# A change to a kernel

A Trainium2 kernel in Tile. Each change is traced through the code before it is run; then its result is given, and at the end why.

## The kernel

This version passes the check below. Parts that the changes do not touch are left out, as marked.

~~~python
from contextlib import ExitStack
import concourse.bass as bass
import concourse.tile as tile
from concourse import mybir
from concourse.masks import make_identity
from concourse._compat import with_exitstack
F32 = mybir.dt.float32
BF = mybir.dt.bfloat16
I32 = mybir.dt.int32
AF = mybir.ActivationFunctionType
ALU = mybir.AluOpType
AX = mybir.AxisListType
PSUM = bass.MemoryType.PSUM
DRAM = bass.MemoryType.DRAM
EPS = 1e-5
def split_edges(n_edges):
    for p in range(128, 0, -1):
        if n_edges % p == 0:
            return p, n_edges // p
@with_exitstack
def general_path(
    ctx: ExitStack,
# ... lines 23 to 34 left out
):
    nc = tc.nc
    P = 128
    N, D = x.shape
    E, A = edge_attr.shape
    L, R = weights.shape[:2]
    NT = (N + P - 1) // P
    NP = NT * P
    K = R * NP
    HI = K // P
    NLAST = N - (NT - 1) * P
    EP, ET = split_edges(E)
    S = P - 1
    T = 4 * ((E // S + 1 + 3) // 4)
    ROWS = T * S + 1
    A1 = A + 1
    W = A + 3
    PAD = float(K + 1)
    DC = D // P
    NB = (R + 1) * DC
    const = ctx.enter_context(tc.tile_pool(name="const", bufs=1))
    dram = ctx.enter_context(tc.tile_pool(name="dram", bufs=1, space=DRAM))
    table = dram.tile([ROWS, W], F32, name="table")
    attr_t = dram.tile([A1, T * P], F32, name="attr_t")
    sums = dram.tile([K, D], F32, name="sums")
    x_mid = [dram.tile([N, D], F32, name=f"x_mid{l}") for l in range(L - 1)]
    def unordered(ins, group, reason):
        tc.declare_no_dep(ins.ins, group=group, reason=reason)
        tc.add_to_no_dep_group(group, ins.ins)
    def after_all(ins, earlier):
        for e in earlier:
            tc.add_manual_dep(ins.ins, e.ins.name, mybir.DependencyInfo(
                mybir.DependencyClass.Sync, mybir.DependencyReason.DATA))
    ident = const.tile([P, P], F32, name="ident")
    make_identity(nc, ident)
    ident_b = const.tile([P, P], BF, name="ident_b")
    nc.vector.tensor_copy(ident_b, ident)
    iota_f = const.tile([P, P], F32, name="iota_f")
    nc.gpsimd.iota(iota_f, pattern=[[1, P]], base=0, channel_multiplier=0,
                   allow_small_or_imprecise_dtypes=True)
    rel = const.tile([P, P], F32, name="rel")
    nc.gpsimd.iota(rel, pattern=[[1, P]], base=0, channel_multiplier=-1,
                   allow_small_or_imprecise_dtypes=True)
    row_f = const.tile([P, 1], F32, name="row_f")
    nc.gpsimd.iota(row_f, pattern=[[1, 1]], base=0, channel_multiplier=1,
                   allow_small_or_imprecise_dtypes=True)
    before = const.tile([P, P], F32, name="before")
    nc.vector.tensor_scalar(before, rel, 0.0, None, op0=ALU.is_gt)
    after = const.tile([P, P], F32, name="after")
    nc.vector.tensor_scalar(after, rel, 0.0, None, op0=ALU.is_lt)
    shift = const.tile([P, P], F32, name="shift")
    nc.vector.tensor_scalar(shift, rel, 1.0, None, op0=ALU.is_equal)
    ones = const.tile([P, P], F32, name="ones")
    nc.vector.memset(ones, 1.0)
    b_sb = const.tile([1, L, D], F32, name="b_sb")
    nc.scalar.dma_start(b_sb, biases[None, :, :])
    ew_sb = const.tile([A1, D], F32, name="ew_sb")
    nc.scalar.dma_start(ew_sb[:A, :], edge_w)
    nc.scalar.dma_start(ew_sb[A:A1, :], edge_b[None, :])
    x0 = const.tile([P, NT, D], F32, name="x0")
# ... lines 95 to 99 left out
    inv = const.tile([P, HI], F32, name="inv")
    src_i = const.tile([P, T], I32, name="src_i")
    seg = const.tile([P, T], F32, name="seg")
    row_i = const.tile([P, T], I32, name="row_i")
    GA = 8
    with tc.tile_pool(name="keys", bufs=1) as keys, tc.tile_pool(name="hot", bufs=3) as hot, \
            tc.tile_pool(name="hist", bufs=1, space=PSUM) as hist_p:
        zero = keys.tile([P, 2048], F32, name="zero")
# ... lines 108 to 114 left out
        pad = keys.tile([P, W], F32, name="pad")
# ... lines 116 to 121 left out
        dst_i = keys.tile([EP, ET], I32, name="dst_i")
        nc.sync.dma_start(dst_i, dst.rearrange("(p t) -> p t", p=EP))
        typ_i = keys.tile([EP, ET], I32, name="typ_i")
        nc.sync.dma_start(typ_i, edge_type.rearrange("(p t) -> p t", p=EP))
        src_e = keys.tile([EP, ET], I32, name="src_e")
        nc.sync.dma_start(src_e, src.rearrange("(p t) -> p t", p=EP))
        lo_i = keys.tile([EP, ET], I32, name="lo_i")
        nc.vector.tensor_scalar(lo_i, dst_i, P - 1, None, op0=ALU.bitwise_and)
        hi_i = keys.tile([EP, ET], I32, name="hi_i")
        nc.vector.tensor_scalar(hi_i, dst_i, 7, None, op0=ALU.arith_shift_right)
        lo = keys.tile([EP, ET], BF, name="lo")
        nc.vector.tensor_copy(lo, lo_i)
        hi = keys.tile([EP, ET], BF, name="hi")
        nc.vector.scalar_tensor_tensor(hi, typ_i, float(NT), hi_i, op0=ALU.mult, op1=ALU.add)
        meta = keys.tile([EP, ET, 3], F32, name="meta")
        nc.vector.memset(meta[:, :, 0], 1.0)
        key = keys.tile([EP, ET], F32, name="key")
# ... lines 139 to 141 left out
        iota_b = keys.tile([P, HI if HI > P else P], BF, name="iota_b")
        nc.gpsimd.iota(iota_b, pattern=[[1, iota_b.shape[1]]], base=0, channel_multiplier=0,
                       allow_small_or_imprecise_dtypes=True)
        before_b = keys.tile([P, P], BF, name="before_b")
        nc.vector.tensor_copy(before_b, before)
        def one_hots(t0, g):
            oh_lo = hot.tile([EP, GA, P], BF, name="oh_lo")
            nc.vector.tensor_tensor(oh_lo[:, :g], iota_b[:EP, None, :P].to_broadcast([EP, g, P]),
                                    lo[:, t0:t0 + g, None].to_broadcast([EP, g, P]), op=ALU.is_equal)
            oh_hi = hot.tile([EP, GA, HI], BF, name="oh_hi")
            nc.vector.tensor_tensor(oh_hi[:, :g], iota_b[:EP, None, :HI].to_broadcast([EP, g, HI]),
                                    hi[:, t0:t0 + g, None].to_broadcast([EP, g, HI]), op=ALU.is_equal)
            return oh_lo, oh_hi
        count_p = hist_p.tile([P, HI], F32, name="count_p")
# ... lines 156 to 161 left out
        count = keys.tile([P, HI], F32, name="count")
        nc.vector.tensor_copy(count, count_p)
        least1 = keys.tile([P, HI], F32, name="least1")
        nc.vector.tensor_scalar(least1, count, 1.0, None, op0=ALU.max)
        nc.vector.reciprocal(inv, least1)
        run_a = keys.tile([P, HI], F32, name="run_a")
        run_b = keys.tile([P, HI], F32, name="run_b")
# ... lines 169 to 175 left out
        first_p = hist_p.tile([P, HI], F32, name="first_p")
        nc.tensor.matmul(first_p, before, count, start=True, stop=False)
        nc.tensor.matmul(first_p, ones, cur, start=False, stop=True)
        first = keys.tile([P, HI], F32, name="first")
        nc.vector.tensor_copy(first, first_p)
        used_p = hist_p.tile([P, HI], F32, name="used_p")
        nc.tensor.matmul(used_p, ident, first, start=True, stop=False, skip_group_check=True)
        place = keys.tile([EP, ET], F32, name="place")
        puts = []
        place_i = keys.tile([EP, ET], I32, name="place_i")
        with tc.tile_pool(name="rank", bufs=3) as rank, \
                tc.tile_pool(name="rank_p", bufs=2, space=PSUM) as rank_p:
            for t0 in range(0, ET, GA):
                g = min(GA, ET - t0)
                rec = rank.tile([EP, GA, W], F32, name="rec", bufs=4)
# ... lines 191 to 194 left out
                for h0 in range(0, g, 4):
                    h = min(4, g - h0)
                    row_p = rank_p.tile([P, 4, P], F32, name="row_p")
# ... lines 198 to 201 left out
                    lo_t = rank.tile([P, 4, P], F32, name="lo_t")
                    nc.vector.tensor_scalar(lo_t[:, :h, :EP], row_p[:, :h, :EP], row_f, None,
                                            op0=ALU.is_equal)
                    same = rank.tile([EP, 4, P], BF, name="same")
# ... lines 206 to 210 left out
                    for i0 in range(0, h, 2):
                        n = min(2, h - i0)
                        at_p = rank_p.tile([EP, 2, HI], F32, name="at_p")
                        for i in range(i0, i0 + n):
                            used = rank.tile([P, HI], F32, name="used", bufs=4)
                            nc.scalar.activation(used, used_p, AF.Copy)
                            j = h0 + i
                            nc.tensor.matmul(used_p, oh_lo[:, j, :], oh_hi[:, j, :], start=False,
                                             stop=(t0 + j == ET - 1), skip_group_check=True)
                            nc.tensor.matmul(at_p[:, i - i0, :], lo_t[:, i, :EP], used,
                                             start=True, stop=False)
                            nc.tensor.matmul(at_p[:, i - i0, :], same[:, i, :EP], oh_hi[:, j, :],
                                             start=False, stop=True)
                        mine = rank.tile([EP, 2, HI], F32, name="mine")
# ... lines 225 to 235 left out
    with tc.tile_pool(name="prep1", bufs=1) as prep1, tc.tile_pool(name="prep", bufs=3) as prep, \
            tc.tile_pool(name="prep_p", bufs=2, space=PSUM) as prep_p:
        key1 = prep1.tile([P, T], F32, name="key1")
        for t0 in range(0, T, GA):
            g = min(GA, T - t0)
            rec = prep.tile([P, GA, W], F32, name="rec_s")
# ... lines 242 to 246 left out
            turned = prep.tile([A1, GA, P], F32, name="turned")
            for h0 in range(0, g, 4):
                h = min(4, g - h0)
                turn_p = prep_p.tile([A1, 4, P], F32, name="turn_p")
# ... lines 251 to 255 left out
        begins = prep1.tile([P, T, 2], F32, name="begins")
        for c0 in range(0, T, 512):
            c1 = min(T, c0 + 512)
            prev_p = prep_p.tile([P, 512], F32, name="prev_p")
# ... lines 260 to 262 left out
            seg_p = prep_p.tile([P, 512], F32, name="prev_p")
# ... lines 264 to 266 left out
        nowhere = prep1.tile([P, 1], F32, name="nowhere")
        nc.vector.tensor_scalar(nowhere, row_f, PAD, None, op0=ALU.add)
        minus = prep1.tile([P, 1], F32, name="minus")
        nc.vector.tensor_scalar(minus, nowhere, 1.0, -1.0, op0=ALU.add, op1=ALU.mult)
        done = prep1.tile([P, 1], F32, name="done")
        nc.vector.tensor_scalar(done, row_f, 0.0, None, op0=ALU.is_gt)
        for c0 in range(0, T, 200):
            c1 = min(T, c0 + 200)
            to_p = prep_p.tile([P, 200, 2], F32, name="to_p")
            for t0 in range(c0, c1, 4):
                h = min(4, c1 - t0)
                oh = prep.tile([P, 4, P], F32, name="oh_seg")
# ... lines 279 to 283 left out
            to = prep.tile([P, 200, 2], F32, name="to")
            nc.vector.tensor_copy(to[:, :c1 - c0], to_p[:, :c1 - c0])
            row_s = prep.tile([P, 200], F32, name="row_s")
# ... lines 287 to 290 left out
    state = ctx.enter_context(tc.tile_pool(name="state", bufs=1))
    x_sb = state.tile([P, NT, D], F32, name="x_sb")
    edge = ctx.enter_context(tc.tile_pool(name="edge", bufs=3))
    wpool = ctx.enter_context(tc.tile_pool(name="wpool", bufs=1))
    node = ctx.enter_context(tc.tile_pool(name="node", bufs=1))
    eps = const.tile([P, 1], F32, name="eps")
    nc.vector.memset(eps, EPS)
    def edge_phase(l, x_rows, readers):
        with tc.tile_pool(name=f"edge_p{l}", bufs=3, space=PSUM) as edge_p:
            last, puts = None, []
            for t0 in range(0, T, 2):
                if t0 % GA == 0:
                    g = min(GA, T - t0)
                    at = edge.tile([A1, GA, P], F32, name="at", bufs=2)
                    nc.sync.dma_start(at[:, :g, :].rearrange("a g p -> a (g p)"),
                                      attr_t[:, t0 * P:(t0 + g) * P])
                xs = edge.tile([P, 2, D], F32, name="xs", bufs=2)
                ew_p = edge_p.tile([P, 2, D], F32, name="ew_p")
# ... lines 309 to 314 left out
                oh = edge.tile([P, 2, P], F32, name="oh")
                nc.vector.tensor_tensor(oh, iota_f[:, None, :].to_broadcast([P, 2, P]),
                                        seg[:, t0:t0 + 2, None].to_broadcast([P, 2, P]), op=ALU.is_equal)
                prod = edge.tile([P, 2, D], F32, name="prod", bufs=2)
                nc.vector.tensor_mul(prod, ew_p, xs)
                msg = edge.tile([P, 2, D], F32, name="msg", bufs=2)
                nc.scalar.activation(msg, prod, AF.Relu)
                sum_p = edge_p.tile([P, 2, D], F32, name="sum_p")
                for i in range(2):
                    if last is None:
                        nc.vector.memset(msg[0:1, 0, :], 0.0)
                    else:
# ... lines 327 to 329 left out
                res = edge.tile([P, 2, D], F32, name="res", bufs=2)
# ... lines 331 to 340 left out
    def load_weights(l):
        w_sb = wpool.tile([P, NB, D], F32, name="w_sb")
        nc.scalar.dma_start(w_sb[:, :R * DC, :], weights[l].rearrange("r (c p) e -> p (r c) e", p=P))
        nc.scalar.dma_start(w_sb[:, R * DC:, :], roots[l].rearrange("(c p) e -> p c e", p=P))
        return w_sb
    def node_phase(l, w_sb, x_in, x_out, puts):
        loads = []
        rows = sums.rearrange("(r c p) d -> c p r d", r=R, p=P)
        with tc.tile_pool(name=f"node_p{l}", bufs=2, space=PSUM) as node_p:
            for c in range(NT):
                n = P if c < NT - 1 else NLAST
                h = node.tile([P, R, D], F32, name="h", bufs=2)
                loads.append(nc.sync.dma_start(h, rows[c]))
                after_all(loads[-1], puts)
                hs = node.tile([P, R, D], F32, name="hs")
                nc.vector.tensor_mul(hs, h, inv[:, c::NT, None].to_broadcast([P, R, D]))
                t_p = node_p.tile([P, NB, P], F32, name="t_p")
# ... lines 358 to 361 left out
                t_s = node.tile([P, NB, P], F32, name="t_s")
                nc.scalar.activation(t_s[:, :NB // 2], t_p[:, :NB // 2], AF.Copy)
                nc.vector.tensor_copy(t_s[:, NB // 2:], t_p[:, NB // 2:])
                o_p = node_p.tile([P, D], F32, name="o_p")
# ... lines 366 to 368 left out
                nc.vector.scalar_tensor_tensor(x_sb[:, c, :], o_p, 0.0, x_in[:, c, :],
                                               op0=ALU.max, op1=ALU.add)
                if x_out is not None:
                    nc.scalar.dma_start(x_out[c * P:c * P + n, :], x_sb[:n, c, :])
                    continue
                y = node.tile([P, D], F32, name="y")
                nc.vector.tensor_add(y, x_sb[:, c, :], x0[:, c, :])
                stats = node.tile([P, nc.vector.BN_STATS_DIM], F32, name="stats")
                nc.vector.bn_stats(stats, y)
                mv = node.tile([P, nc.vector.BN_AGGR_DIM], F32, name="mv")
                nc.vector.bn_aggr(mv, stats)
                std = node.tile([P, 1], F32, name="std")
                nc.scalar.activation(std, mv[:, 1:2], AF.Sqrt, bias=eps)
                rstd = node.tile([P, 1], F32, name="rstd")
                nc.vector.reciprocal(rstd, std)
                o_s = node.tile([P, D], F32, name="o_s", bufs=2)
# ... lines 385 to 393 left out
def ordered_path(ctx, tc, x, attr_laid, A, weights, roots, biases, edge_w, edge_b, out, src, src_i, seg, place_i, consts, x_root,
                 first_rows, node_i):
    nc = tc.nc
    P = 128
    N, D = x.shape
    E = src.shape[0]
    L, R = weights.shape[:2]
    NT = (N + P - 1) // P
    T = (E + P - 1) // P
    T -= T % -2
    U = T // 2
    assert OCT * A == P
    DC = D // P
    WK = R * WIN
    AHEAD = 9
    order, _, _, least, most = schedule(N, E, 1)
    span_of = {u: s for s in spans_of(N, E) for u in range(*s)}
    reach = []
    for u, (lo, hi) in enumerate(zip(least, most)):
        if u < order[0]:
            reach.append((ASIDE + lo, ASIDE + hi))
        elif lo // RING == hi // RING:
# ... lines 416 to 419 left out
    dram = ctx.enter_context(tc.tile_pool(name="dram_o", bufs=1, space=DRAM))
    x_mid = [dram.tile([N, D], F32, name=f"x_mid{l}") for l in range(L - 1)]
    big = ctx.enter_context(tc.tile_pool(name="big", bufs=1))
    ew_sb = big.tile([P, 2, D], F32, name="ew_sb")
    nc.vector.memset(ew_sb, 0.0)
    for j in range(OCT):
        nc.scalar.dma_start(ew_sb[j * A:(j + 1) * A, j % 2, :], edge_w)
    seed = big.tile([P, 2, D], F32, name="seed")
    for i in range(2):
        nc.scalar.dma_start(seed[:, i, :], edge_b[None, :].to_broadcast([P, D]))
    bias = big.tile([PARTS, 2, D], BF, name="bias")
    with tc.tile_pool(name="bias_s", bufs=1) as bias_s:
        left = bias_s.tile([P, D], F32, name="left")
        nc.scalar.dma_start(left, edge_b[None, :].to_broadcast([P, D]))
        row = bias_s.tile([P, 1], F32, name="row")
        nc.vector.tensor_copy(row, node_i)
        is_row = bias_s.tile([P, PARTS], F32, name="is_row")
        part = bias_s.tile([P, D], BF, name="part")
        rows_of = bias_s.tile([P, D], F32, name="rows_of")
# ... lines 439 to 446 left out
    x_all = big.tile([P, NT, D], F32, name="x_all")
    acc = big.tile([P, DC + 1, R, ASIDE + 2 * P + WIN], F32, name="acc")
    inv = big.tile([P, NT, R], F32, name="inv")
    zero = big.tile([P, 1], F32, name="zero_o")
    nc.vector.memset(zero, 0.0)
    eps = big.tile([P, 1], F32, name="eps")
    nc.vector.memset(eps, EPS)
    full_ones = big.tile([P, P], BF, name="full_ones")
# ... lines 455 to 464 left out
    came = big.tile([P, 2 * FIRST, P], F32, name="came")
    came_i = came.bitcast(I32)
    edge = ctx.enter_context(tc.tile_pool(name="edge", bufs=2))
    rows = ctx.enter_context(tc.tile_pool(name="rows", bufs=ROWS))
    wpool = ctx.enter_context(tc.tile_pool(name="wpool", bufs=1))
    o_pool = ctx.enter_context(tc.tile_pool(name="o_p", bufs=1, space=PSUM))
    r_pool = ctx.enter_context(tc.tile_pool(name="r_p", bufs=1, space=PSUM))
    at_groups = list(dict.fromkeys(u // GROUP for u in order))
    def first_of(p, n):
        return p == 0 or order[p - 1] // n != order[p] // n
    def last_of(p, n):
        return p == U - 1 or order[p + 1] // n != order[p] // n
    def opens(u):
        p = order.index(u)
        return p == 0 or span_of[order[p - 1]] != span_of[u]
    def closes(u):
        p = order.index(u)
        return p == U - 1 or span_of[order[p + 1]] != span_of[u]
    def load_x(c0):
        n = min(6, NT - 1 - c0)
        if n > 0:
            nc.scalar.dma_start(x_all[:, c0:c0 + n, :], x[c0 * P:(c0 + n) * P, :].rearrange("(c p) d -> p c d", p=P))
        if c0 + 6 >= NT - 1:
            last = N - (NT - 1) * P
            nc.scalar.dma_start(x_all[:last, NT - 1, :], x[N - last:, :])
    def load_root(l):
        r_sb = wpool.tile([P, DC, D], F32, name="r_sb")
        nc.sync.dma_start(r_sb, roots[l].rearrange("(c p) e -> p c e", p=P))
        b_sb = wpool.tile([P, D], F32, name="b_sb")
        nc.sync.dma_start(b_sb, biases[l:l + 1, :].to_broadcast([P, D]))
        return r_sb, b_sb
    def load_at(g):
        at = edge.tile([P, GROUP // 2, P], F32, name="at", bufs=3)
        nc.sync.dma_start(at.rearrange("p q e -> p (q e)"), attr_laid[g])
        return at
    def find_came():
        e = 2 * P * order[0]
        nc.scalar.dma_start(came_i.rearrange("p t e -> p (t e)"),
                            src[e:e + 2 * FIRST * P][None, :].to_broadcast([P, 2 * FIRST * P]))
        for t in range(2 * FIRST):
            nc.vector.tensor_scalar(came[:, t, :], came_i[:, t, :], node_i[:, 0:1], None, op0=ALU.is_equal)
    def layer(l, r_sb, b_sb, ats, early, pools):
        h_pool = pools.enter_context(tc.tile_pool(name="h_p", bufs=2, space=PSUM))
        ew_pool = pools.enter_context(tc.tile_pool(name="ew_p", bufs=OCT, space=PSUM))
        share = 2 if l > 0 else 1
        _, starts, moved, _, _ = schedule(N, E, share)
        taken, turns, added, banks = stages(N, E, share)
        by_step = lambda steps: {p: [s for s in steps if steps[s] == p] for p in set(steps.values())}
        take_at, turn_at, add_at = by_step(taken), by_step(turns), by_step(added)
        x_rows = x if l == 0 else x_mid[l - 1]
        w_sb = wpool.tile([P, R * DC, D], F32, name="w_sb")
        CH = DC + 1 if l == 0 else DC
        xs, ew_ps, ohs, h_ps, h_ss, o_ps, rs = {}, {}, {}, {}, {}, {}, {}
        x0s, mvs, oh_bs, t_ss, places = {}, {}, {}, {}, []
        r_next, ats_next, early_next = (None, None), {}, {}
        seen, h_bank = [0], {}
        def gather(u):
            p = order.index(u)
            if p < FIRST:
                xs[u // 2] = early[u // 2]
            else:
                if first_of(p, 2):
                    xs[u // 2] = room(rows, D)
                gather_pair(nc, xs[u // 2], x_rows, src_i, u)
        def pairs_of(q):
            return range(min(2, U - 2 * q))
        def seed_ew(q):
            for u in range(2 * q, 2 * q + len(pairs_of(q))):
                ew_ps[u] = ew_pool.tile([P, 2, D], F32, name="ew_p")
                if len(ew_ps) > OCT:
                    nc.scalar.activation(ew_ps[u], seed, AF.Copy)
        def make_ew(q):
            n = len(pairs_of(q))
            at = ats[2 * q // GROUP][:, q % (GROUP // 2), :]
            done = seen[0]
            seen[0] += n
            for k in range(max(0, min(n, OCT - done))):
                nc.tensor.matmul(ew_ps[2 * q + k].rearrange("p i d -> p (i d)"), full_ones[:PARTS, :],
                                 bias.rearrange("p i d -> p (i d)"), start=True, stop=False)
            for k in range(n):
                half = slice(k * 2 * A, (k + 1) * 2 * A)
                nc.tensor.matmul(ew_ps[2 * q + k].rearrange("p i d -> p (i d)"), at[half, :],
                                 ew_sb[half].rearrange("p i d -> p (i d)"), start=False, stop=True,
                                 skip_group_check=done + k >= OCT)
        def gather_early(p):
            u = order[p]
            if first_of(p, 2):
                early_next[u // 2] = room(rows, D)
            gather_pair(nc, early_next[u // 2], x_mid[l], src_i, u)
        def complete(q):
            for k in pairs_of(q):
                rest = (r_pool if k else o_pool).tile([P, 2, D], F32, name="r_p" if k else "o_p")
                for i in range(2):
                    nc.tensor.matmul(rest[:, i, :], came[:, 4 * q + 2 * k + i - 2 * order[0], :], x_all[:, 0, :],
                                     start=True, stop=True)
                nc.vector.tensor_add(xs[q][:, k], rest, xs[q][:, k])
        def weigh(q, pairs=None):
            pairs = pairs_of(q) if pairs is None else pairs
            for k in pairs:
                nc.vector.tensor_mul(xs[q][:, k], ew_ps[2 * q + k], xs[q][:, k])
            there = xs[q][:, pairs.start:pairs.stop]
            nc.scalar.activation(there, there, AF.Relu)
        def one_hot(q):
            ohs[q] = edge.tile([P, 4, WK], F32, name="oh", bufs=3)
            n = 2 * len(pairs_of(q))
            for t in range(n):
                nc.vector.tensor_scalar(ohs[q][:, t, :], iota_w, seg[:, 4 * q + t:4 * q + t + 1], None,
                                        op0=ALU.is_equal)
            if l == 0:
                oh_bs[q] = edge.tile([P, 4, WK], BF, name="oh_b", bufs=3)
                nc.scalar.activation(oh_bs[q][:, :n], ohs[q][:, :n], AF.Copy)
        def reduce(u):
            span = span_of[u]
            bank, part = banks[span]
            first = opens(u) and part == 0
            if first:
                h_bank[bank] = h_pool.tile([P, 4 * P], F32, name="h_p")
            if opens(u):
                h_ps[span] = h_bank[bank][:, part * D:] if share > 1 else h_bank[bank]
            h_p = h_ps[span]
            if turned(span):
                for i in range(2):
                    t = u % 2 * 2 + i
                    nc.tensor.matmul(h_p[:WK, :D], ohs[u // 2][:, t, :], xs[u // 2][:, u % 2, i, :],
                                     start=(i == 0 and first), stop=(i == 1 and closes(u)), skip_group_check=True)
                    if l == 0:
                        nc.tensor.matmul(h_p[:WK, D:D + 1], oh_bs[u // 2][:, t, :], full_ones[:, 0:1],
                                         start=False, stop=(i == 1 and closes(u)), skip_group_check=True)
                return
            for d in range(CH):
                for i in range(2):
                    nc.tensor.matmul(h_p[:, d * WK:(d + 1) * WK],
                                     xs[u // 2][:, u % 2, i, d * P:(d + 1) * P] if d < DC else full_ones,
                                     (ohs if d < DC else oh_bs)[u // 2][:, u % 2 * 2 + i, :],
                                     start=(i == 0 and d == 0 and first), stop=(i == 1 and closes(u)), skip_group_check=True)
        def take(span):
            n = D + 1 if l == 0 else D
            h_ss[span] = edge.tile([P, D + 1], F32, name="h_s", bufs=4)
            nc.scalar.activation(h_ss[span][:WK, :n], h_ps[span][:WK, :n], AF.Copy)
        def turn(span):
            for d in range(DC):
                nc.tensor.transpose(h_ps[span][:, d * WK:(d + 1) * WK], h_ss[span][:WK, d * P:(d + 1) * P], ident[:WK, :WK])
            if l == 0:
                nc.tensor.matmul(h_ps[span][:, DC * WK:(DC + 1) * WK], h_ss[span][:WK, D:D + 1].to_broadcast([WK, P]),
                                 ident[:WK, :WK], start=True, stop=True)
        def add(span):
            u = span[0]
            if places[:1] != [u // 8]:
                u0 = u // 8 * 8
                _, loaded = nc.values_load_multi_w_load_instructions(
                    place_i[0:1, u0:min(u0 + 8, U)], engines=[mybir.EngineType.DVE], min_val=0,
                    max_val=ASIDE + 2 * P - 1, skip_runtime_bounds_check_because="it is a place in acc")
                places[:] = [u // 8, *loaded]
            place = nc.s_assert_within(places[1 + u % 8], *reach[u],
                                       skip_runtime_bounds_check_because="it is a place in acc")
            there = acc[:, :CH, :, bass.ds(place, WIN)]
            nc.vector.tensor_tensor(there, h_ps[span][:, :CH * WK].rearrange("p (c r w) -> p c r w", c=CH, r=R), there, op=ALU.add)
        def root_turn(c):
            rs[c] = r_pool.tile([P, 2, DC * P], F32, name="r_p")
            for d in range(DC):
                nc.tensor.transpose(rs[c][:, 0, d * P:(d + 1) * P], x_all[:, c, d * P:(d + 1) * P], ident)
        def root_turned(c):
            t_ss[c] = edge.tile([P, DC, P], F32, name="t_s", bufs=1)
            nc.scalar.activation(t_ss[c], rs[c][:, 0, :], AF.Copy)
        def root_mul(c):
            for d in range(DC):
                nc.tensor.matmul(rs[c][:, 1, :], t_ss[c][:, d, :], r_sb[:, d, :], start=(d == 0), stop=(d == DC - 1))
        def root_keep(c):
            nc.vector.tensor_add(x_root[:, at_root[c], :], rs[c][:, 1, :], b_sb)
            if l == L - 1:
                nc.vector.tensor_add(x_all[:, c, :], x_all[:, c, :], x0s[c])
        def node_mul(c, part):
            n = min(P, N - c * P)
            slot = slot_of(c)
            o_p = o_ps[c, part] = (r_pool if part and c < 2 else o_pool).tile(
                [P, 2, D], F32, name="r_p" if part and c < 2 else "o_p")
            for j, r in enumerate(((0,), (1, 2))[part]):
                for d in range(DC):
                    nc.tensor.matmul(o_p[:n, j, :], acc[:, d, r, slot:slot + n], w_sb[:, r * DC + d, :],
                                     start=(d == 0), stop=(d == DC - 1))
            if l == 0 and part == 0:
                for r in range(R):
                    nc.tensor.transpose(o_p[:n, 1, r:r + 1], acc[0:1, DC, r, slot:slot + n], ident[0:1, 0:1])
        def slot_of(c):
            return c % (RING // P) * P if c > 1 else ASIDE + c * P
        def move():
            there = acc[:, :CH, :, ASIDE + P:ASIDE + 2 * P]
            nc.vector.tensor_add(there, there, acc[:, :CH, :, P:2 * P])
        def wrap():
            nc.vector.tensor_add(acc[:, :CH, :, :WIN], acc[:, :CH, :, :WIN], acc[:, :CH, :, RING:ASIDE])
        def clear(slot):
            nc.scalar.activation(acc[:, :CH, :, slot:slot + P],
                                 zero[:, :, None, None].to_broadcast([P, CH, R, P]), AF.Copy)
            if slot == 0:
                nc.scalar.activation(acc[:, :CH, :, RING:ASIDE], zero[:, :, None, None].to_broadcast([P, CH, R, WIN]),
                                     AF.Copy)
        def node_end(c, part):
            n = min(P, N - c * P)
            o_p = o_ps[c, part]
            if l == 0 and part == 0:
                nc.vector.tensor_scalar(inv[:n, c, :], o_p[:n, 1, :R], 1.0, None, op0=ALU.max)
                nc.vector.reciprocal(inv[:n, c, :], inv[:n, c, :])
            root = x_root[:n, at_root[c], :]
            for j, r in enumerate(((0,), (1, 2))[part]):
                nc.vector.scalar_tensor_tensor(root, o_p[:n, j, :], inv[:n, c, r:r + 1], root, op0=ALU.mult, op1=ALU.add)
            if part == 0:
                return
            nc.vector.scalar_tensor_tensor(x_all[:n, c, :], root, 0.0, x_all[:n, c, :], op0=ALU.max, op1=ALU.add)
            if l < L - 1:
                nc.sync.dma_start(x_mid[l][c * P:c * P + n, :], x_all[:n, c, :])
                return
            stats = edge.tile([P, nc.vector.BN_STATS_DIM], F32, name="stats")
            nc.vector.bn_stats(stats[:n], x_all[:n, c, :])
            mv = mvs[c] = edge.tile([P, nc.vector.BN_AGGR_DIM + 1], F32, name="mv")
            nc.vector.bn_aggr(mv[:n, :nc.vector.BN_AGGR_DIM], stats[:n])
        def deviate(c):
            n = min(P, N - c * P)
            nc.scalar.activation(mvs[c][:n, 2:3], mvs[c][:n, 1:2], AF.Sqrt, bias=eps[:n])
        def norm(c):
            n = min(P, N - c * P)
            mv = mvs[c]
            nc.vector.reciprocal(mv[:n, 1:2], mv[:n, 2:3])
            nc.vector.tensor_scalar(x_all[:n, c, :], x_all[:n, c, :], mv[:n, 0:1], mv[:n, 1:2],
                                    op0=ALU.subtract, op1=ALU.mult)
            nc.sync.dma_start(out[c * P:c * P + n, :], x_all[:n, c, :])
        def load_x0(c):
            n = min(P, N - c * P)
            x0s[c] = edge.tile([P, D], F32, name="x0", bufs=2)
            if n < P:
                nc.vector.memset(x0s[c], 0.0)
            nc.sync.dma_start(x0s[c][:n, :], x[c * P:c * P + n, :])
        node_at = {s: c for c, s in enumerate(starts)}
        turns_of = [node_at[s] for s in sorted(node_at)]
        at_root = {c: (j + 2 * FIRST) % ROOTS for j, c in enumerate(turns_of)}
        root_at = {}
        for j, c in enumerate(turns_of):
            step = max(3 + int((U - 110) * (1 - (1 - j / NT) ** 0.5)), max(root_at, default=-1) + 6)
            if j >= ROOTS:
                step = max(step, starts[turns_of[j - ROOTS]] + 5)
            assert step + 8 <= starts[c]
            root_at[step] = c
        for it in range(-11, max(starts) + 8):
            def pair(k):
                return order[it + k] if 0 <= it + k < U else None
            if pair(AHEAD) is not None:
                gather(pair(AHEAD))
            if l < L - 1 and 0 <= it + AHEAD - U < FIRST:
                gather_early(it + AHEAD - U)
            if l == 0 and it == 20:
                find_came()
            if pair(AHEAD) is not None and pair(AHEAD) // GROUP not in ats:
                ats[pair(AHEAD) // GROUP] = load_at(pair(AHEAD) // GROUP)
            if l == 0 and it >= -4 and (it + 4) % 20 == 0 and (it + 4) // 20 * 6 < NT - 1:
                load_x((it + 4) // 20 * 6)
            if it == 10:
                nc.sync.dma_start(w_sb, weights[l].rearrange("r (c p) e -> p (r c) e", p=P))
            if l == L - 1 and it + 2 in root_at:
                load_x0(root_at[it + 2])
            if l < L - 1 and it == U - 10:
                r_next = load_root(l + 1)
            if l < L - 1 and U - 10 <= it < U - 8:
                ats_next[at_groups[it - U + 10]] = load_at(at_groups[it - U + 10])
            if pair(0) is not None:
                reduce(pair(0))
            for span in take_at.get(it, ()):
                take(span)
            if pair(5) is not None and first_of(it + 5, 2):
                make_ew(pair(5) // 2)
            for span in turn_at.get(it, ()):
                turn(span)
            if pair(3) is not None and first_of(it + 3, 2):
                if l > 0 and it + 3 < FIRST:
                    complete(pair(3) // 2)
                if pair(3) // 2 != order[-1] // 2:
                    weigh(pair(3) // 2)
            if pair(3) is not None and pair(3) // 2 == order[-1] // 2:
                weigh(pair(3) // 2, range(pair(3) % 2, pair(3) % 2 + 1))
            if pair(6) is not None and first_of(it + 6, 2):
                seed_ew(pair(6) // 2)
            if it - 6 in root_at:
                root_keep(root_at[it - 6])
            if it in root_at:
                root_turn(root_at[it])
            if it - 2 in root_at:
                root_turned(root_at[it - 2])
            if it - 3 in root_at:
                root_mul(root_at[it - 3])
            if it == moved:
                move()
            if it - 2 == moved:
                clear(P)
            if it - 2 in node_at:
                node_end(node_at[it - 2], 0)
            if it - 4 in node_at:
                node_end(node_at[it - 4], 1)
                clear(slot_of(node_at[it - 4]))
            if it + 1 in node_at and slot_of(node_at[it + 1]) == 0:
                wrap()
            if it in node_at:
                node_mul(node_at[it], 0)
            if it - 2 in node_at:
                node_mul(node_at[it - 2], 1)
            if it - 5 in node_at and l == L - 1:
                deviate(node_at[it - 5])
            if it - 6 in node_at and l == L - 1:
                norm(node_at[it - 6])
            if pair(2) is not None and first_of(it + 2, 2):
                one_hot(pair(2) // 2)
            for span in add_at.get(it, ()):
                add(span)
        return (*r_next, ats_next, early_next)
    with tc.manual_schedule():
        state = (*load_root(0), {}, first_rows)
        for l in range(L):
            with ExitStack() as pools:
                state = layer(l, *state, pools)
WIN = 40
RING = 1024
ASIDE = RING + WIN
ROOTS = 24
GROUP = 8
ROWS = 8
OCT = 4
PARTS = 3
FIRST = 6
ASTRAY = 1024
def spans_of(N, E):
    P = 128
    U = -(-E // (2 * P))
    K = first_pairs(N, E)
    node = lambda e: N * min(1.0, e / E) ** 2
    spans, u = [], 0
    while u < U:
        v = u + 1
        while v < U and v != K:
            wide = node(2 * P * (v + 1)) - node(2 * P * u)
            if wide + 2 + 3 * wide / (2 * P * (v + 1 - u)) ** 0.5 > WIN:
                break
            v += 1
        spans.append((u, v))
        u = v
    return spans
def turned(span):
    return span[0] > 0 and span[1] > span[0] + 1
def first_pairs(N, E):
    P = 128
    U = -(-E // (2 * P))
    done = min(U, -(-int(E * min(1.0, (P / N) ** 0.5)) // (2 * P)) + 4)
    return -(-done // GROUP) * GROUP
def order_of(N, E):
    U = -(-E // 256)
    K = first_pairs(N, E)
    return list(range(K, U)) + list(range(K - 1, -1, -1))
def stages(N, E, share):
    order = order_of(N, E)
    at = {u: p for p, u in enumerate(order)}
    spans = sorted(spans_of(N, E), key=lambda s: min(at[s[0]], at[s[1] - 1]))
    opens = [min(at[u], at[v - 1]) for u, v in spans]
    closes = [max(at[u], at[v - 1]) for u, v in spans]
    taken, turns, added, banks = {}, {}, {}, {}
    groups, n = [], 0
    while n < len(spans):
        m = n + 1
        while m < min(n + share, len(spans)) and closes[m] - closes[m - 1] <= 4:
            m += 1
        groups.append(range(n, m))
        n = m
    for k, group in enumerate(groups):
        done = closes[group[-1]]
        late = k + 2 < len(groups)
        some = any(turned(spans[n]) for n in group)
        by = min(opens[groups[k + 2][0]] - 1, done + (4 if some else 3)) if late else 0
        by = max(by, done + 1 + some)
        for j, n in enumerate(group):
            s = spans[n]
            banks[s] = k, j
            added[s] = by
            if turned(s):
                turns[s] = max(done + 1, by - 1)
                taken[s] = max(done + 1, turns[s] - 1)
            elif late and j < len(group) - 1:
                added[s] = max(done + 1, by - 1)
    return taken, turns, added, banks
def schedule(N, E, share):
    P = 128
    U = -(-E // (2 * P))
    NT = -(-N // P)
    K = first_pairs(N, E)
    spans = spans_of(N, E)
    order = order_of(N, E)
    added = {s: p + 1 for s, p in stages(N, E, share)[2].items()}
    done = []
    for c in range(NT):
        edges = E * min(1.0, (P * (c + 1) / N) ** 0.5)
        u = U if c == NT - 1 else min(U, -(-int(edges) // (2 * P)) + 4)
        done.append(max(added[s] for s in spans if s[0] >= K and (s[0] < u or s[0] == K)))
    node = lambda e: int(N * min(1.0, max(0.0, e / E)) ** 2)
    least = [node(2 * P * u - ASTRAY) for u in range(U)]
    most = [node(2 * P * u + ASTRAY) for u in range(U)]
    moved = done[1] + 1
    starts = [0] * NT
    step = moved
    for c in range(2, NT):
        step = starts[c] = max(done[c] + 2, step + 4)
    starts[1] = max([step + 4] + [added[s] for s in spans if s[0] < K and any(most[u] + WIN > P for u in range(*s))])
    starts[0] = max(max(added.values()), starts[1] + 4)
    for u, v in spans:
        p = added[u, v]
        if u >= K:
            assert all(p <= starts[c] or least[u] >= P * (c + 1) for c in range(2, NT))
            assert p <= moved or least[u] >= 2 * P
            assert all(p < starts[c] or least[u] >= P * c for c in range(8, NT, 8))
            for b in range(RING // P + 1, (most[u] + WIN - 1) // P + 1):
                assert (moved + 2 if b - RING // P == 1 else starts[b - RING // P] + 4) < p
        else:
            assert most[u] <= 2 * P and (p <= starts[1] or most[u] + WIN <= P)
    return order, starts, moved, least, most
def room(rows, D):
    return rows.tile([128, 2, 2, D], F32, name="xs", bufs=ROWS)
def gather_pair(nc, xs, x_rows, src_i, u):
    for i in range(2):
        nc.gpsimd.indirect_dma_start(
            out=xs[:, u % 2, i, :], out_offset=None, in_=x_rows[:, :],
            in_offset=bass.IndirectOffsetOnAxis(ap=src_i[:, 2 * u + i:2 * u + i + 1], axis=0))
@with_exitstack
def kernel_body(ctx, tc, x, src, dst, edge_attr, edge_type, weights, roots, biases, edge_w,
                            edge_b, attr_laid, src_laid, dst_laid, type_laid, out):
    nc = tc.nc
    P = 128
    N, D = x.shape
    E = src.shape[0]
    NT = (N + P - 1) // P
    TC = src_laid.shape[1]
    T = (E + P - 1) // P
    T -= T % -2
    U = T // 2
    WK = 3 * WIN
    K = schedule(N, E, 1)[0][0]
    keep = ctx.enter_context(tc.tile_pool(name="keep", bufs=1))
    ident = keep.tile([P, P], F32, name="ident_o")
    make_identity(nc, ident)
    ones = keep.tile([1, P], F32, name="ones_o")
    nc.vector.memset(ones, 1.0)
    iota_w = keep.tile([P, WK], F32, name="iota_w")
    nc.gpsimd.iota(iota_w, pattern=[[1, WK]], base=0, channel_multiplier=0,
                   allow_small_or_imprecise_dtypes=True)
    node_i = keep.tile([P, 1], F32, name="node_i")
    nc.gpsimd.iota(node_i, pattern=[[0, 1]], base=0, channel_multiplier=1, allow_small_or_imprecise_dtypes=True)
    src_i = keep.tile([P, TC], I32, name="src_io")
    seg = keep.tile([P, TC], F32, name="seg_o")
    place_i = keep.tile([1, U], I32, name="place_i")
    flag = keep.tile([1, 1], I32, name="flag")
    x_root = keep.tile([P, ROOTS, D], F32, name="x_root")
    with tc.tile_pool(name="look", bufs=1) as look, tc.tile_pool(name="look_p", bufs=2, space=PSUM) as look_p, \
            tc.manual_schedule():
        nc.sync.dma_start(src_i, src_laid)
        dst_raw = look.tile([P, TC], I32, name="dst_raw")
        nc.scalar.dma_start(dst_raw, dst_laid)
        typ_raw = look.tile([P, TC], I32, name="typ_raw")
        nc.sync.dma_start(typ_raw, type_laid)
        limits = look.tile([1, 2, U], F32, name="limits")
        nc.gpsimd.iota(limits, pattern=[[2 * ASTRAY, 2], [2 * P, U]], base=-ASTRAY, channel_multiplier=0,
                       allow_small_or_imprecise_dtypes=True)
        ends = look.tile([P, 4], F32, name="ends")
        nc.vector.memset(ends, 0.0)
        base_i = look.tile([1, U + 1], I32, name="base_i")
        nc.vector.memset(base_i, 0)
        nc.vector.tensor_scalar(limits, limits, 0.0, float(E), op0=ALU.max, op1=ALU.min)
        nc.vector.scalar_tensor_tensor(limits, limits, N / E ** 2, limits, op0=ALU.mult, op1=ALU.mult)
        first_rows = {}
        for u in schedule(N, E, 1)[0][:FIRST]:
            if u // 2 not in first_rows:
                j = 4 * len(first_rows)
                first_rows[u // 2] = x_root[:, j:j + 4, :].rearrange("p (k i) d -> p k i d", k=2)
            gather_pair(nc, first_rows[u // 2], x, src_i, u)
        dst_t = look.tile([P, TC], F32, name="dst_t")
        nc.vector.tensor_copy(dst_t, dst_raw)
        base = look.tile([1, U], F32, name="base")
        nc.vector.tensor_scalar(base, dst_t[0:1, 0:2 * U:2], float(N - 1), 0.0, op0=ALU.min, op1=ALU.max)
        base_g = look.tile([1, U], F32, name="base_g")
        nc.vector.tensor_copy(base_g, base)
# ... lines 946 to 948 left out
        base_p = look_p.tile([P, 512], F32, name="base_p", bufs=1)
# ... lines 950 to 952 left out
        astray = look.tile([1, 1], F32, name="astray")
        nc.vector.tensor_reduce(astray, limits, AX.XY, ALU.max)
        off = look.tile([P, TC], F32, name="off")
        nc.vector.tensor_tensor(off[:, :2 * U].rearrange("p (u i) -> p u i", i=2),
                                dst_t[:, :2 * U].rearrange("p (u i) -> p u i", i=2),
                                base_p[:, :U, None].to_broadcast([P, U, 2]), op=ALU.subtract)
        tiles, last = divmod(E, P)
        nc.vector.tensor_reduce(ends[:, 0:1], off[:, :tiles], AX.X, ALU.max)
        nc.vector.tensor_reduce(ends[:, 2:3], off[:, :tiles], AX.X, ALU.min)
        if last:
# ... lines 963 to 965 left out
        beyond = look.tile([P, 1], F32, name="beyond")
        nc.vector.tensor_tensor(beyond, ends[:, 0:1], ends[:, 1:2], op=ALU.max)
        nc.vector.tensor_scalar(beyond, beyond, float(1 - WIN), None, op0=ALU.add)
        nc.vector.scalar_tensor_tensor(beyond, ends[:, 2:3], -1.0, beyond, op0=ALU.mult, op1=ALU.max)
        beyond_p = look_p.tile([1, P], F32, name="beyond_p", bufs=1)
        nc.tensor.transpose(beyond_p, beyond, ident)
        worst = look.tile([1, 1], F32, name="worst")
        nc.vector.tensor_reduce(worst, beyond_p, AX.X, ALU.max)
        nc.vector.tensor_tensor(worst, worst, astray, op=ALU.max)
        nc.vector.tensor_scalar(flag, worst, 0.0, None, op0=ALU.is_gt)
        typ_t = look.tile([P, TC], F32, name="typ_t")
        nc.vector.tensor_copy(typ_t, typ_raw)
        nc.vector.tensor_copy(base_i[:, :U], base_g)
        ring_i = look.tile([1, U + 1], I32, name="ring_i")
        nc.vector.tensor_scalar(ring_i, base_i, RING - 1, None, op0=ALU.bitwise_and)
        ring = look.tile([1, U + 1], F32, name="ring")
# ... lines 982 to 992 left out
_INS = ['x', 'src', 'dst', 'edge_attr_32', 'edge_type_3', 'L0_gnn_weights', 'L0_gnn_roots',
        'L0_gnn_biases', 'L0_gnn_edge_w', 'L0_gnn_edge_b']
def laid_out(inputs):
    import numpy as _np
    P = 128
    attr = _np.asarray(inputs["edge_attr_32"])
    E, A = attr.shape
    U = -(-E // (2 * P))
    G = -(-U // GROUP)
    rows = _np.zeros((G * GROUP * 2 * P, A), attr.dtype)
    rows[:E] = attr
    laid = rows.reshape(G, GROUP // 2, 2, 2, P, A).transpose(0, 2, 3, 5, 1, 4)
    out = {"attr_laid": _np.ascontiguousarray(laid).reshape(G, OCT * A, GROUP // 2 * P)}
    for name, pad in (("src", 0), ("dst", 0), ("edge_type_3", 1000)):
        a = _np.full(U * 2 * P, pad, _np.asarray(inputs[name]).dtype)
# ... lines 1008 to 1010 left out
def kernel(**inputs):
# ... lines 1012 to 1018 left out
    for name in _INS:
        a = _np.ascontiguousarray(inputs[name])
        arrays[f"in_{name}_dram"] = a
        args.append(nc.dram_tensor(f"in_{name}_dram", a.shape, _mybir.dt.from_np(a.dtype),
                                   kind="ExternalInput").ap())
    for name, a in laid_out(inputs).items():
        arrays[f"in_{name}_dram"] = a
        args.append(nc.dram_tensor(f"in_{name}_dram", a.shape, _mybir.dt.from_np(a.dtype),
                                   kind="ExternalInput").ap())
    shape = tuple(inputs["x"].shape)
    args.append(nc.dram_tensor("out_0_dram", shape, _mybir.dt.float32, kind="ExternalOutput").ap())
# ... lines 1030 to 1034 left out
~~~

## The check

Each version is built for the chip and then run in the instruction-level simulator with its race detector on. The run must end, and the outputs must be finite and agree with the reference within bounds. A version can fail by a data race, a semaphore race, a deadlock, NaN or inf, wrong values, a read of memory that it has not written, or a refusal by the build. The simulator fills memory that was never written with NaN and refuses most reads of bytes that still belong to an earlier tile. Tile gives a tile its slot at its first write; tiles of one tag take their slots in the order in which the code first writes them, while other ready work may be reordered; a deadlock over slots is found when the kernel is built.

## Change 1, to the kernel above

~~~diff
--- before.py
+++ after.py
@@ -728,8 +728,8 @@
                 reduce(pair(0))
             for span in take_at.get(it, ()):
                 take(span)
-            if pair(5) is not None and first_of(it + 5, 2):
-                make_ew(pair(5) // 2)
+            if pair(6) is not None and first_of(it + 6, 2):
+                make_ew(pair(6) // 2)
             for span in turn_at.get(it, ()):
                 turn(span)
             if pair(3) is not None and first_of(it + 3, 2):
@@ -739,8 +739,8 @@
                     weigh(pair(3) // 2)
             if pair(3) is not None and pair(3) // 2 == order[-1] // 2:
                 weigh(pair(3) // 2, range(pair(3) % 2, pair(3) % 2 + 1))
-            if pair(6) is not None and first_of(it + 6, 2):
-                seed_ew(pair(6) // 2)
+            if pair(7) is not None and first_of(it + 7, 2):
+                seed_ew(pair(7) // 2)
             if it - 6 in root_at:
                 root_keep(root_at[it - 6])
             if it in root_at:
~~~

### Trace

1. The diff, hunk by hunk.
- Hunk 1: `make_ew` moves from position `it + 5` to `it + 6`. It touches the PE matmuls into tag `ew_p` and reads of `at`, `ew_sb` and `bias`.
- Hunk 2: `seed_ew` moves from `it + 6` to `it + 7`. It touches allocation of tag `ew_p` (`bufs=OCT`, 4) and the ScalarE copy of `seed`.
No shape, engine or tag name changes.

2. Is the seed still before its matmul? A group q whose first position is p is seeded at step p-7 and made at step p-6. Before the change these were p-6 and p-5. The distance of one step stays. `if len(ew_ps) > OCT` and `seen` count in the same order, so the first four tiles still get the `start=True` bias matmul and later ones the ScalarE seed. Closed by `max(0, min(n, OCT - done))`.

3. First trips. The loop begins at `range(-11, ...)`. The first group, p=0, is seeded at -7 and made at -6; the second is seeded at -5 and made at -4. None falls before -11. `load_at` runs at p-9, three steps before `make_ew`, and waits come from the tile dependency. Near the layer's end the last use of an older `at` group moves earlier, so the three `at` slots come free no later than before. Closed.

4. Bank count: `o_p` 1, `r_p` 1, `h_p` 2, `ew_p` 4, which makes eight. `h_p` at `part * D` with share 2 fits one 512-fp32 bank for D=256, and `[P, 2, D]` is then also one bank. The Trainium skill's PSUM page gives eight 2 KiB banks per partition, so `ew_p` has no fifth slot.

5. Middle trip with full groups at p=0, 2, 4 and so on. Group p is weighed at step p-3. Group p+4 takes its two slots, seeded at p+4-7 = p-3, the same step. In the loop body `weigh(pair(3) // 2)` stands before `seed_ew(pair(7) // 2)`. The VectorE multiplies that read the old tiles therefore come first, and the ScalarE copy can wait on them. There is now no spare step, yet the order holds.

6. Are groups always full? `order_of` gives K..U-1, then K-1..0, and K is a multiple of GROUP. `pairs_of` returns `range(min(2, U - 2 * q))`, so with odd U the group of u=U-1 has one member, in the middle of the order. Call its position p0.
- a starts at p0-4: a0, a1 in slots 0, 1.
- b starts at p0-2: b0, b1 in slots 2, 3.
- c at p0: c0 takes slot 0 from a0.
- d (K-1, K-2) starts at p0+1: d0 takes slot 1 from a1, and d1 takes slot 2 from b0.
Before the change, d is seeded at (p0+1)-6 = p0-5, and b is weighed at (p0-2)-3 = p0-5. The weigh is written first, so the old offset is exactly enough.
After it, d is seeded at p0-6, while `weigh` of b stays at p0-5. At p0-6 the live tiles are b0, b1, c0, d0 and d1: five on four slots.

7. What does the write to d1 wait for? It needs b0's last read, `nc.vector.tensor_mul(xs[q][:, k], ew_ps[2 * q + k], xs[q][:, k])`, written one step later. The body is under `tc.manual_schedule()`, so the written order is kept. The slot request precedes the read whose completion frees the slot. This is a slot cycle, found at the build, rather than a wrong value.

8. Is U odd? The input sizes are in lines not printed (`setup_inputs`), so U is not fixed here. `first_of(p, 2)` and the minimum in `pairs_of` are needed only where a group has one member, since with even U every group begins at an even position. The old offset of 6, with the seed placed after the weigh, is also the exact limit for odd U. These point to odd U without proving it.

9. Other places. The last group, p=U-2, is weighed one pair at a time, but no group is seeded after it, and the next layer opens a new pool. `complete`, `gather` and the `xs` rows keep their steps. PE and ScalarE access to one `ew_p` bank is ordered through the tile's dependencies. Closed.

10. Weighing. With even U, the riskiest access is the seed of group p+4 over group p, closed by the weigh standing earlier in the same step. With odd U, the fifth live `ew_p` tile makes a wait on a later instruction, certain on every schedule and met at the build. The printed treatment of a short group makes the second case more likely, so a slot deadlock is forecast, with the size of U as the uncertainty.

Verdict before the run: it deadlocks (chance of passing: 36 in 100).

### Result

The version deadlocked.

~~~text
DeadlockException: Deadlock detected!
Tile ew_p_9472 (needed by I-9473, InstActivation from kernel.py::535) is waiting for a slot of tag 'ew_p' (without tag= or offset=, a tile's tag is its name) of pool 'ew_p' (bufs=4); all of that tag's slots are held by ew_p_9384, ew_p_9402, ew_p_9404, ew_p_9470.
Tile xs_9624 (needed by I-9627, InstDMACopy from kernel.py::886) is waiting for a slot of tag 'xs' (without tag= or offset=, a tile's tag is its name) of pool 'rows' (bufs=8); all of that tag's slots are held by xs_9183, xs_9256, xs_9309, xs_9331, xs_9387, xs_9456, xs_9511, xs_9569.
Tile h_p_9493 (needed by I-9494, InstMatmult from kernel.py::596) is waiting for a slot of tag 'h_p' (without tag= or offset=, a tile's tag is its name) of pool 'h_p' (bufs=2); all of that tag's slots are held by h_p_9428, h_p_9463.
If the tiles on a line above must be live at the same time, raise bufs= for their tag or give some of them another tag.
  line 1030, in kernel: with _tile.TileContext(nc) as tc:
~~~

## Trying a fix

Step 6 found the shortage after the short group, which bites one group later: `ew_p_9384` is c0, 9402 and 9404 are d, 9470 and 9472 are e. e1 needs c0's slot at p0-4; `weigh` comes at p0-3. A repair must seed d and e one step later.

~~~diff
--- before.py
+++ after.py
@@ -475,4 +475,6 @@
     def last_of(p, n):
         return p == U - 1 or order[p + 1] // n != order[p] // n
+    def late(p):
+        return p > 2 and first_of(p - 3, 2)
     def opens(u):
         p = order.index(u)
@@ -729,6 +731,7 @@
             for span in take_at.get(it, ()):
                 take(span)
-            if pair(6) is not None and first_of(it + 6, 2):
-                make_ew(pair(6) // 2)
+            for p in (it + 5, it + 6):
+                if 0 <= p < U and first_of(p, 2) and late(p) == (p == it + 5):
+                    make_ew(order[p] // 2)
             for span in turn_at.get(it, ()):
                 turn(span)
@@ -740,6 +743,7 @@
             if pair(3) is not None and pair(3) // 2 == order[-1] // 2:
                 weigh(pair(3) // 2, range(pair(3) % 2, pair(3) % 2 + 1))
-            if pair(7) is not None and first_of(it + 7, 2):
-                seed_ew(pair(7) // 2)
+            for p in (it + 6, it + 7):
+                if 0 <= p < U and first_of(p, 2) and late(p) == (p == it + 6):
+                    seed_ew(order[p] // 2)
             if it - 6 in root_at:
                 root_keep(root_at[it - 6])
~~~

Only the two groups after the short one, at p0+1 and p0+3, return to the old distance; all others keep the earlier one. Their seeds fall at p0-5 and p0-3, after `weigh` of b and c. The next group, seeded at p0-2, follows `weigh` of d. Seed order and `seen` stay in group order, and the bank total stays eight. The `xs` and `h_p` waits should vanish with the stall. A hidden second fault is the remaining, small risk. Chance of passing: 91 in 100.

The patched version passed the check.

The pass confirms that returning two groups per layer to the old distance is enough; the patched version was not run on a chip. It cures the fault and gives up one step of lead for d and e. "must seed d and e one step later" is not proven: in the failing run both tiles of d and the first of e got slots, and e's second seed stuck only because VectorE was itself held by work behind it. Delaying d may be more order than needed, as no run tested e alone.

## Why change 1 failed

The deciding rule is that a write may wait for a slot only if the read that frees it can still be issued. ScalarE stops at e's second seed, in step p0-4. The VectorE multiply of c in step p0-3 then never comes, so VectorE must itself be held by work behind that seed.

A likely link is `clear`, written after `seed_ew` on ScalarE, followed by `add` into `acc` ahead of that multiply; the message does not name it. The `h_p` line fits an `add` not yet done, and the `xs` line is a further wait.

Before the change, `seed_ew` at p-6 stood in the same step as that multiply and after it in the body. Every wait for an `ew_p` slot therefore pointed back in the written order.

On a chip. The build stops while the instructions are being ordered, so no program exists and nothing reaches a chip.

The trace in hindsight. Step 6 decided it, by finding the one-tile group that breaks the four-slot rotation, but it stopped at d without checking e, and step 7 named the wrong victim.

Step 6's "five on four slots" for d1 is right as a count in written order, but step 7's "a slot cycle" there is false, because d got both its slots. A reader written one step later on another engine was not enough by itself. Step 10's "certain on every schedule" fails for d1 likewise.

Step 8 could only infer an odd U, since the sizes are not printed. One of its reasons was false: `first_of(p, 2)` is needed with even U too, because it makes each group's work run once, at its first pair. The patched version settles it: with even U every group starts at an even position, `late` is then never true there, and the patch would have changed nothing. Step 4's D=256 also rested on an unprinted shape.

To carry over. When a change seeds rotating tiles a step earlier, list each tile's slot predecessor by position through any short group, and compare the seed's step with that predecessor's last read. Where the read is written later, also check whether its engine waits on work queued behind the seed.
